# Layer-1 attention: score tiles handled in pairs, with most row sums of the exponentials moved from ScalarE to VectorE

A Trainium2 kernel in raw Bass, reviewed for correctness before it was run.

## The reference

~~~python
import numpy as np
import jax
import jax.numpy as jnp
def _softmax(x, axis=-1):
    return jax.nn.softmax(x, axis=axis)
def _gelu(x):
    return jax.nn.gelu(x, approximate=True)
def _silu(x):
    return jax.nn.silu(x)
def _sigmoid(x):
    return jax.nn.sigmoid(x)
def _layernorm(x, axis=-1, eps=1e-05):
    m = jnp.mean(x, axis=axis, keepdims=True)
    v = jnp.var(x, axis=axis, keepdims=True)
    return (x - m) / jnp.sqrt(v + eps)
def _scatter_add(tgt, idx, src, axis=0):
    return tgt.at[idx].add(src)
def _segment_sum(src, seg, n):
    return jax.ops.segment_sum(src, seg, n)
kernel_name = 'mk_prb_d2_jaxref_r8_741ee9'
def setup_inputs(seed: int=0):
    np.random.seed(seed)
    _w = jnp.asarray
    def _L0_attn_setup():
        import jax, jax.numpy as jnp
        import numpy as np
        NUM_HEADS = 16
        def _heads(t, B, N, H, hd):
            return t.reshape(B, N, H, hd).transpose(0, 2, 1, 3)
        key = jax.random.key(seed)
        ks = jax.random.split(key, 9)
        B, N, D = (2, 256, 128)
        w = 0.02
        return {'x': jax.random.normal(ks[0], (B, N, D), dtype=jnp.float32), 'wq': jax.random.normal(ks[1], (D, D), dtype=jnp.float32) * w, 'bq': jax.random.normal(ks[2], (D,), dtype=jnp.float32) * w, 'wk': jax.random.normal(ks[3], (D, D), dtype=jnp.float32) * w, 'bk': jax.random.normal(ks[4], (D,), dtype=jnp.float32) * w, 'wv': jax.random.normal(ks[5], (D, D), dtype=jnp.float32) * w, 'bv': jax.random.normal(ks[6], (D,), dtype=jnp.float32) * w, 'wo': jax.random.normal(ks[7], (D, D), dtype=jnp.float32) * w, 'bo': jax.random.normal(ks[8], (D,), dtype=jnp.float32) * w}
    _L0_attn_in = _L0_attn_setup()
    def _L0_ffn_setup():
        import jax, jax.numpy as jnp
        import numpy as np
        B, T, C, I, E = (4, 256, 128, 352, 7)
        def _swiglu(h, w1, w2, w3):
            return jax.nn.silu(h @ w1.T) * (h @ w3.T) @ w2.T
        key = jax.random.key(seed)
        ks = jax.random.split(key, 9)
        sc_c = 1.0 / np.sqrt(C)
        sc_i = 1.0 / np.sqrt(I)
        return {'x': jax.random.normal(ks[0], (B, T, C), jnp.float32), 'router_w': jax.random.normal(ks[1], (E, C), jnp.float32) * sc_c, 'routing_bias': jnp.zeros((E,), jnp.float32), 'sw1': jax.random.normal(ks[2], (I, C), jnp.float32) * sc_c, 'sw2': jax.random.normal(ks[3], (C, I), jnp.float32) * sc_i, 'sw3': jax.random.normal(ks[4], (I, C), jnp.float32) * sc_c, 'ew1': jax.random.normal(ks[5], (E, I, C), jnp.float32) * sc_c, 'ew2': jax.random.normal(ks[6], (E, C, I), jnp.float32) * sc_i, 'ew3': jax.random.normal(ks[7], (E, I, C), jnp.float32) * sc_c}
    _L0_ffn_in = _L0_ffn_setup()
    def _L1_attn_setup():
        import math
        import jax, jax.numpy as jnp
        import numpy as np
        N_HEADS = 16
        D_EMBED = 128
        key = jax.random.key(seed)
        ks = jax.random.split(key, 5)
        b, l, d = (2, 256, D_EMBED)
        return {'x': jax.random.normal(ks[0], (b, l, d), dtype=jnp.float32), 'w_in': jax.random.normal(ks[1], (3 * d, d), dtype=jnp.float32) * 0.02, 'b_in': jax.random.normal(ks[2], (3 * d,), dtype=jnp.float32) * 0.02, 'w_out': jax.random.normal(ks[3], (d, d), dtype=jnp.float32) * 0.02, 'b_out': jax.random.normal(ks[4], (d,), dtype=jnp.float32) * 0.02}
    _L1_attn_in = _L1_attn_setup()
    def _L1_ffn_setup():
        import jax, jax.numpy as jnp
        import numpy as np
        INPUT_SIZE = 128
        OUTPUT_SIZE = 128
        key = jax.random.key(seed)
        kx, kt, kp, ktn, kpn = jax.random.split(key, 5)
        x = jax.random.normal(kx, (8, 256, INPUT_SIZE), dtype=jnp.float32)
        theta = jax.random.normal(kt, (INPUT_SIZE, OUTPUT_SIZE), dtype=jnp.float32) * 0.02
        phi = jax.random.normal(kp, (INPUT_SIZE, OUTPUT_SIZE), dtype=jnp.float32) * 0.02
        theta_noise = jax.random.normal(ktn, (INPUT_SIZE, OUTPUT_SIZE), dtype=jnp.float32) * 0.01
        phi_noise = jax.random.normal(kpn, (INPUT_SIZE, OUTPUT_SIZE), dtype=jnp.float32) * 0.01
        return {'x': x, 'theta': theta, 'phi': phi, 'theta_noise': theta_noise, 'phi_noise': phi_noise}
    _L1_ffn_in = _L1_ffn_setup()
    _d = {'L0_attn_x': _L0_attn_in['x'], 'L0_attn_wq': _L0_attn_in['wq'], 'L0_attn_bq': _L0_attn_in['bq'], 'L0_attn_wk': _L0_attn_in['wk'], 'L0_attn_bk': _L0_attn_in['bk'], 'L0_attn_wv': _L0_attn_in['wv'], 'L0_attn_bv': _L0_attn_in['bv'], 'L0_attn_wo': _L0_attn_in['wo'], 'L0_attn_bo': _L0_attn_in['bo'], 'L0_ffn_router_w': _L0_ffn_in['router_w'], 'L0_ffn_routing_bias': _L0_ffn_in['routing_bias'], 'L0_ffn_sw1': _L0_ffn_in['sw1'], 'L0_ffn_sw2': _L0_ffn_in['sw2'], 'L0_ffn_sw3': _L0_ffn_in['sw3'], 'L0_ffn_ew1': _L0_ffn_in['ew1'], 'L0_ffn_ew2': _L0_ffn_in['ew2'], 'L0_ffn_ew3': _L0_ffn_in['ew3'], 'L1_attn_w_in': _L1_attn_in['w_in'], 'L1_attn_b_in': _L1_attn_in['b_in'], 'L1_attn_w_out': _L1_attn_in['w_out'], 'L1_attn_b_out': _L1_attn_in['b_out'], 'L1_ffn_theta': _L1_ffn_in['theta'], 'L1_ffn_phi': _L1_ffn_in['phi'], 'L1_ffn_theta_noise': _L1_ffn_in['theta_noise'], 'L1_ffn_phi_noise': _L1_ffn_in['phi_noise']}
    _x0 = _d['L0_attn_x']
    _d['L0_attn_x'] = jax.random.normal(jax.random.fold_in(jax.random.key(seed), 1), (4, 1024, 128), dtype=_x0.dtype)
    del _x0
    return _d
def reference(L0_attn_x, L0_attn_wq, L0_attn_bq, L0_attn_wk, L0_attn_bk, L0_attn_wv, L0_attn_bv, L0_attn_wo, L0_attn_bo, L0_ffn_router_w, L0_ffn_routing_bias, L0_ffn_sw1, L0_ffn_sw2, L0_ffn_sw3, L0_ffn_ew1, L0_ffn_ew2, L0_ffn_ew3, L1_attn_w_in, L1_attn_b_in, L1_attn_w_out, L1_attn_b_out, L1_ffn_theta, L1_ffn_phi, L1_ffn_theta_noise, L1_ffn_phi_noise):
    def _L0_attn_ref(x, wq, bq, wk, bk, wv, bv, wo, bo):
        import jax, jax.numpy as jnp
        import numpy as np
        NUM_HEADS = 16
        def _heads(t, B, N, H, hd):
            return t.reshape(B, N, H, hd).transpose(0, 2, 1, 3)
        B, N, D = x.shape
        H = NUM_HEADS
        hd = D // H
        q = _heads(x @ wq.T + bq, B, N, H, hd)
        k = _heads(x @ wk.T + bk, B, N, H, hd)
        v = _heads(x @ wv.T + bv, B, N, H, hd)
        q2 = jnp.sum(q * q, axis=-1)
        k2 = jnp.sum(k * k, axis=-1)
        qk = jnp.einsum('bhid,bhjd->bhij', q, k)
        d2 = jnp.maximum(q2[..., :, None] + k2[..., None, :] - 2.0 * qk, 1e-12)
        attn = jax.nn.softmax(-jnp.sqrt(d2), axis=-1)
        out = jnp.einsum('bhij,bhjd->bhid', attn, v)
        out = out.transpose(0, 2, 1, 3).reshape(B, N, D)
        return out @ wo.T + bo
    def _L0_ffn_ref(x, router_w, routing_bias, sw1, sw2, sw3, ew1, ew2, ew3):
        import jax, jax.numpy as jnp
        import numpy as np
        B, T, C, I, E = (4, 256, 128, 352, 7)
        def _swiglu(h, w1, w2, w3):
            return jax.nn.silu(h @ w1.T) * (h @ w3.T) @ w2.T
        b, t, c = x.shape
        shared_out = _swiglu(x, sw1, sw2, sw3)
        logits = jnp.clip(x @ router_w.T + routing_bias, -50.0, 50.0)
        probs = jax.nn.sigmoid(logits)
        num_switched = 1
        topk_probs, topk_idx = jax.lax.top_k(probs, num_switched)
        topk_probs = jnp.clip(topk_probs, 1e-08, 1.0 - 1e-08)
        xf = x.reshape(-1, c)
        sel = topk_idx.reshape(-1)
        p = topk_probs.reshape(-1)
        switched = jnp.zeros_like(xf)
        n_experts = ew1.shape[0]
        for e in range(n_experts):
            y = _swiglu(xf, ew1[e], ew2[e], ew3[e])
            w = jnp.where(sel == e, p, 0.0)
            switched = switched + w[:, None] * y
        switched = switched.reshape(b, t, c)
        total_weight = 0.5 + topk_probs.sum(axis=-1)
        total_weight = jnp.clip(total_weight[..., None] + 1e-08, 0.5, 2.0)
        return 0.5 / total_weight * shared_out + switched / total_weight
    def _L1_attn_ref(x, w_in, b_in, w_out, b_out):
        import math
        import jax, jax.numpy as jnp
        import numpy as np
        N_HEADS = 16
        D_EMBED = 128
        b, l, d = x.shape
        h = N_HEADS
        scale = 1.0 / math.sqrt(d // h)
        x_proj = (x @ w_in.T + b_in).reshape(b, l, h, -1)
        q, k, v = jnp.split(x_proj, 3, axis=-1)
        att = jnp.einsum('blhd,bmhd->blmh', q, k) * scale
        att = jax.nn.softmax(att, axis=2)
        opt = jnp.einsum('blmh,blhd->blhd', att, v).reshape(b, l, d)
        return opt @ w_out.T + b_out
    def _L1_ffn_ref(x, theta, phi, theta_noise, phi_noise):
        import jax, jax.numpy as jnp
        import numpy as np
        INPUT_SIZE = 128
        OUTPUT_SIZE = 128
        real = jnp.einsum('bti,io->bto', x, jnp.cos(theta + theta_noise))
        imag = jnp.einsum('bti,io->bto', x, jnp.sin(phi + phi_noise))
        return jnp.sqrt(real * real + imag * imag)
    x = L0_attn_x
    xn = _layernorm(x, axis=-1)
    x = x + _L0_attn_ref(xn, L0_attn_wq, L0_attn_bq, L0_attn_wk, L0_attn_bk, L0_attn_wv, L0_attn_bv, L0_attn_wo, L0_attn_bo) + _L0_ffn_ref(xn, L0_ffn_router_w, L0_ffn_routing_bias, L0_ffn_sw1, L0_ffn_sw2, L0_ffn_sw3, L0_ffn_ew1, L0_ffn_ew2, L0_ffn_ew3)
    xn = _layernorm(x, axis=-1)
    x = x + _L1_attn_ref(xn, L1_attn_w_in, L1_attn_b_in, L1_attn_w_out, L1_attn_b_out) + _L1_ffn_ref(xn, L1_ffn_theta, L1_ffn_phi, L1_ffn_theta_noise, L1_ffn_phi_noise)
    return x
_drawn_inputs = setup_inputs
def setup_inputs(seed=0):
    import zlib
    import numpy as np
    out = dict(_drawn_inputs(seed))
    spreads = {'L0_ffn_routing_bias': (0.0, 0.1)}
    factors = {'L0_attn_wq': 8.0,
     'L0_attn_bq': 8.0,
     'L0_attn_wk': 8.0,
     'L0_attn_bk': 8.0,
     'L0_attn_wv': 8.0,
     'L0_attn_bv': 8.0,
     'L0_attn_wo': 8.0,
     'L0_attn_bo': 2.966,
     'L1_attn_b_in': 8.0,
     'L1_attn_b_out': 3.105,
     'L1_ffn_theta': 8.0,
     'L1_ffn_theta_noise': 8.0}
    for name, (base, spread) in spreads.items():
        noise = np.random.default_rng([zlib.crc32(name.encode()), seed]).standard_normal(out[name].shape)
        drawn = base * np.exp(spread * noise) if base else spread * noise
        out[name] = jnp.asarray(drawn.astype(out[name].dtype))
    for name, factor in factors.items():
        out[name] = (out[name] * factor).astype(out[name].dtype)
    return out
~~~

## The kernel before

This version passed the check below.

Parts that the change does not touch are left out, as marked.

~~~python
from contextlib import ExitStack, contextmanager
import concourse.bass as bass
import numpy as np
from concourse import mybir
F32 = mybir.dt.float32
BF16 = mybir.dt.bfloat16
I32 = mybir.dt.int32
U32 = mybir.dt.uint32
ALU = mybir.AluOpType
ACT = mybir.ActivationFunctionType
AX = mybir.AxisListType.X
P = 128
B, N, D = 4, 1024, 128
H = 16
HD = D // H
NT = N // P
HEADS = B * H
GROUP = 4
GROUPS = HEADS // GROUP
E, I = 7, 352
NE = E + 1
ICH = [(0, 128), (128, 128), (256, 96)]
EPS = 1e-5
VW = HD + 1
PAIRS = [(0, 0), (0, 1), (1, 0), (1, 1), (0, 2), (2, 0)]
SUM_ROW = len(PAIRS) * HD
ROWS = SUM_ROW + 6
KROWS = 72
SCALE1 = float(1.0 / np.sqrt(HD))
BOUND = [900.0, 80.0]
JOBS = 5
TILES = GROUPS * JOBS
SHARED = B * NT
PLACES = TILES - SHARED
assert PLACES >= SHARED + E - 1
IP = 3 * P
PACKS = {
# ... lines 38 to 43 left out
TWO_PI = [6.28125, 0.0019350051879882812, 3.0199159819e-07]
MAGIC = 12582912.0
@contextmanager
def phase_semaphores(nc):
    sems = []
    def take(name):
        sems.append(nc.alloc_semaphore(name=name))
# ... lines 51 to 66 left out
def wait_alone(eng, sem, value, passed):
    eng.wait_ge(sem, value)
    eng.sem_inc(passed, 1)
def bcast(ap, axis, n):
    return ap.unsqueeze(axis).to_broadcast([*ap.shape[:axis], n, *ap.shape[axis:]])
def load_constants(nc, ctx, early, d, R):
    sb = lambda n, s, t=F32: ctx.enter_context(nc.sbuf_tensor(n, s, t))
    sb_early = lambda n, s, t=F32: early.enter_context(nc.sbuf_tensor(n, s, t))
# ... lines 75 to 89 left out
    with phase_semaphores(nc) as take, ExitStack() as own:
        tmp = lambda n, s, t=F32: own.enter_context(nc.sbuf_tensor(n, s, t))
# ... lines 92 to 113 left out
        def _(dve):
# ... lines 115 to 134 left out
            nc.vector.tensor_scalar(ang[:, :, :], ang[:, :, :], 3.1415925, -3.1415925,
                                    ALU.min, ALU.max).then_inc(reduced, 1)
            dve.wait_ge(loaded, 64)
            chain.step(nc.vector.tensor_scalar(R["bq0s"][:], R["bq0"][:], -2.0, None, ALU.mult))
# ... lines 139 to 146 left out
def prepare(nc, d, R, layer):
    first = layer == 0
    L = str(layer)
    is_last = lambda b: isinstance(b, int) and b == B - 1
    with phase_semaphores(nc) as take, ExitStack() as ctx:
        sb = lambda n, s, t=F32: ctx.enter_context(nc.sbuf_tensor(n + L, s, t))
        ps = lambda n, s: ctx.enter_context(nc.psum_tensor(n + L, s, F32))
        sem = lambda n: take("p_" + n + L)
        X, WT = R["X"], R["WT"]
# ... lines 156 to 192 left out
        def inputs_in(eng, b):
            alone = isinstance(b, int) and b == 0
            eng.wait_ge(in_first if alone else in_rest,
                        16 * (1 if first else 2 + GROUP * (1 if alone else B - 1)))
        tiles = lambda name, lo, hi: d[name][lo * N:hi * N, :].rearrange("(t p) c -> p t c", p=P)
        @block.sync
        def _(sp):
            for lo, hi, done in ((0, 1, in_first), (1, B, in_rest)):
                span = slice(lo * NT, hi * NT)
                if not first and lo:
                    sp.wait_ge(yr_ready, 1)
                sp.dma_start(X[:, span, :], tiles("x", lo, hi)).then_inc(done, 16)
                if not first:
                    sp.dma_start(ysh[:, span, :], tiles("yg", lo, hi)).then_inc(done, 16)
                    for u in range(lo * GROUP, hi * GROUP):
                        b, g = divmod(u, GROUP)
# ... lines 209 to 243 left out
        def _(pe):
# ... lines 245 to 255 left out
            def batch(b):
                pe.wait_ge(xt_ready, 2 * b) if first else pe.wait_ge(mix_out, 4 * b)
                for t in range(NT):
                    pe.wait_ge(xn_ready, NT * b + t + 1)
# ... lines 260 to 312 left out
            pe.wait_ge(top_ready, 1)
            nc.tensor.transpose(pK[0:1, 0:64], top[:], R["ident"][0:64, 0:64]).then_inc(turned, 1)
        @block.scalar
        def _(act):
            def keep_attention(b):
                for half in range(2):
                    cols = slice(half * 512, (half + 1) * 512)
                    act.wait_ge(att_p, NT * b + 4 * (half + 1))
                    cp = nc.scalar.activation(att[:, cols], pX[:, cols], ACT.Copy)
                cp.then_inc(att_ready, 1)
# ... lines 323 to 327 left out
            def batch(b):
# ... lines 329 to 332 left out
                for half in range(2):
                    cols = slice(half * 512, (half + 1) * 512)
                    act.wait_ge(xt_p, NT * b + 4 * (half + 1))
                    nc.scalar.activation(xt[:, cols], pX[:, cols], ACT.Copy).then_inc(xt_ready, 1)
                q_bias, q_scale = (R["bq0s"], -2.0) if first else (R["bq1"], 1.0)
# ... lines 338 to 340 left out
                act.wait_ge(stored, 16 * n_stores * b)
                nc.scalar.activation(qp[:, 0, :], pQ[:], ACT.Identity, bias=q_bias[:], scale=q_scale).then_inc(qk_f, 1)
                act.wait_ge(k_p, b + 1)
                act.wait_ge(kp_ready, b)
                nc.scalar.activation(kf[:], pK[:], ACT.Identity, bias=R["bk" + L][:])
                nc.scalar.activation(kp[:, 0, :], pK[:], ACT.Identity, bias=R["bk" + L][:]).then_inc(qk_f, 1)
                if not first and not is_last(b):
                    keep_attention(b + 1)
# ... lines 349 to 403 left out
        def _(dve):
# ... lines 405 to 409 left out
            BEGIN_STEPS, STEPS = 3, (5 if first else 2)
            x_of = lambda b, t: X[:, bass.ds(b * NT + t, 1), :].rearrange("p o c -> p (o c)")
            col = lambda tile, b, t: tile[:, bass.ds(b * NT + t, 1), :].rearrange("p o c -> p (o c)")
            def add_experts(b):
                inputs_in(dve, b)
                for y, k, added in ((ysh, 0, sh_added), (yro, 1, ro_added)):
                    if k == 1:
                        dve.wait_ge(yr_ready, b + 1)
                    for t in range(NT):
                        weight = WT[:, bass.ds(b * NT + t, 1), k:k + 1].rearrange("p o c -> p (o c)")
                        add = nc.vector.scalar_tensor_tensor(out=x_of(b, t), in0=col(y, b, t), scalar=weight,
                                                             in1=x_of(b, t), op0=ALU.mult, op1=ALU.add)
                    add.then_inc(added, 1)
                    dve.wait_ge(added, b + 1)
            def begin(b):
# ... lines 425 to 428 left out
                if not first:
# ... lines 430 to 434 left out
                    dve.wait_ge(wo_added, b + 1)
                    nc.vector.tensor_tensor(xb, xb, bcast(R["bo0"][:], 1, NT), ALU.add).then_inc(x_ready, 1)
                    wait_alone(dve, x_ready, b + 1, passed)
                for t in range(NT):
# ... lines 439 to 444 left out
                begins.wait()
                nc.vector.tensor_scalar(mv[:, :, 1], mv[:, :, 1], EPS, None, ALU.add).then_inc(var_ready, 1)
                dve.wait_ge(std_ready, b + 1)
                begins.step(nc.vector.reciprocal(rstd[:], rstd[:]))
# ... lines 449 to 456 left out
            def batch(b):
# ... lines 458 to 474 left out
                else:
                    nc.vector.tensor_tensor(R["V1"][:, bass.ds(b * NT, NT), :],
                                            pV[:].rearrange("p (t c) -> p t c", c=D),
                                            bcast(R["bv1"][:], 1, NT), ALU.add).then_inc(v_out, 1)
                gm = R["gmax"][:, bass.ds(b + layer * B, 1)]
                if not is_last(b):
                    begin(b + 1)
                if first:
                    dve.wait_ge(route_p, b + 1)
                    nc.vector.tensor_tensor(R["LG"][:, bass.ds(b * NT, NT), :],
                                            pK[:, 0:64].rearrange("p (t e) -> p t e", e=8)[:, :, 0:E],
                                            bcast(R["rb"][:], 1, NT), ALU.add).then_inc(route_out, 1)
                    dve.wait_ge(sum_out, b + 1)
                    chain.step(nc.vector.tensor_tensor(sumr[:], sums[:], sump[:, 0, :], ALU.subtract))
# ... lines 489 to 493 left out
                else:
                    wait_alone(dve, sum_p, b + 1, passed)
                    nc.vector.tensor_reduce(gm, pQ[0:64, :], axis=AX, op=ALU.max).then_inc(sum_out, 1)
                    dve.wait_ge(mix_out, 4 * b + 4)
                    dve.wait_ge(mag_used, b)
                    nc.vector.tensor_tensor(mag[:, :, :], ri[:, :, 0, :], ri[:, :, 1, :], ALU.add).then_inc(pow_ready, 1)
                    dve.wait_ge(mag_ready, b + 1)
                    xb = X[:, bass.ds(b * NT, NT), :]
                    nc.vector.tensor_tensor(xb, xb, mag[:, :, :], ALU.add).then_inc(mag_used, 1)
                assert chain.count == STEPS, chain.count
            each_batch(dve, batch, begin)
# ... lines 505 to 507 left out
            nc.vector.tensor_reduce(top[:], R["gmax"][:, layer * B:(layer + 1) * B], axis=AX,
                                    op=ALU.max).then_inc(top_ready, 1)
            dve.wait_ge(turned, 1)
            chain.step(nc.vector.tensor_reduce(over[:], pK[0:1, 0:64], axis=AX, op=ALU.max))
# ... lines 512 to 516 left out
def route(nc, d, R):
    TOK = B * NT
    with phase_semaphores(nc) as take, ExitStack() as ctx:
        sb = lambda n, s, t=F32: ctx.enter_context(nc.sbuf_tensor("r_" + n, s, t))
# ... lines 521 to 528 left out
        rank_p = ctx.enter_context(nc.psum_tensor("r_rank", [P, TOK * E], F32))
        count_p = ctx.enter_context(nc.psum_tensor("r_count", [P, TOK * E], F32))
# ... lines 531 to 533 left out
        OH, WT = R["LG"], R["WT"]
        @block.sync
        def _(sp):
            for tile, name in ((tri, "tri"), (ones, "all_ones"), (marks, "marks"), (slots, "slots")):
                sp.dma_start(tile[:], d[name]).then_inc(loaded, 16)
        @block.tensor
        def _(pe):
# ... lines 541 to 546 left out
        def _(dve):
# ... lines 548 to 550 left out
            chain.step(nc.vector.memset(R["expert"][:], 0))
            nc.vector.tensor_scalar(OH[:, :, :], OH[:, :, :], -50.0, 50.0, ALU.max, ALU.min).then_inc(clipped, 1)
            dve.wait_ge(e_ready, 1)
            chain.step(nc.vector.tensor_scalar(pr[:, :, :], pr[:, :, :], 1.0, None, ALU.add))
# ... lines 555 to 624 left out
        def _(act):
            act.wait_ge(clipped, 1)
            nc.scalar.activation(pr[:, :, :], OH[:, :, :], ACT.Exp, scale=-1.0).then_inc(e_ready, 1)
CH = 8
RING = 3
# ... lines 630 to 640 left out
HIDDEN_AT = [(2, 2), (2, 6), (3, 2)]
ROUND = ring_uses(True, True)
CYCLE = len(ROUND)
assert CYCLE % RING == 0 and len(HIDDEN_AT) == (JOBS + 1) // 2
FIRST, LAST = ring_uses(True, False), ring_uses(False, True)
ALONE = [u for u in ROUND if u[0] != "qk"]
ALONE = [u for u in ALONE if u[0] in ("tokens", "up")] + [u for u in ALONE if u[0] in ("hidden", "down")]
def attention0(nc, d, R):
    layer, L = 0, "0"
    SLOTS = 2
    with phase_semaphores(nc) as take, ExitStack() as ctx:
        sb = lambda n, s, t=F32: ctx.enter_context(nc.sbuf_tensor(n + L, s, t))
        ps = lambda n, s: ctx.enter_context(nc.psum_tensor(n + L, s, F32))
        sem = lambda n: take("a0_" + n)
        S = [sb(f"scores{i}", [P, CH * N]) for i in range(GROUP)]
# ... lines 656 to 684 left out
        Q, K = 0, 1
        CHG = GROUP * CH
# ... lines 687 to 705 left out
        def pv(pe, group, place, j):
            if j == 0:
                pe.wait_ge(val_in[place], 16 * (group + 1))
                if place >= 2:
                    pe.wait_ge(att_ready, GROUP * group + place - 1)
                pe.wait_ge(exp_done, GROUP * group + place + 1)
            for c in range(4):
                mm = nc.tensor.matmul(pvb[place % 2][32 * c:32 * c + VW, 0:256], val[place][:, j, :],
# ... lines 714 to 752 left out
        def keep_tokens(dve, uses, base):
            tile = filled(dve, uses, base, ("tokens", 0))
            nc.vector.tensor_copy(xjt[:], tile[:, 0:JOBS * P]).then_inc(ring_free, 1)
        def keep_up(dve, uses, base, v):
            for j in range(JOBS):
                tile = filled(dve, uses, base, ("up", j))
                nc.vector.tensor_copy(h1[:, j, :], tile[:, 0:I]).then_inc(h1_done, 1)
                dve.wait_ge(h1_done, JOBS * v + j + 1)
                nc.vector.tensor_tensor(gate[:, j, 0:I], h1[:, j, :], tile[:, 512:512 + I],
                                        ALU.mult).then_inc(ring_free, 1)
        def tanh(act, uses, base):
            act.wait_ge(ring_free, count(uses, base, ("up", JOBS - 1)))
            nc.scalar.activation(h1[:, :, :], h1[:, :, :], ACT.Tanh, scale=0.5).then_inc(tanh_done, 1)
        def hidden(pool, v):
            pool.wait_ge(tanh_done, v + 1)
            nc.gpsimd.tensor_tensor(h1[:, :, :], h1[:, :, :], gate[:, :, 0:I], ALU.mult).then_inc(part_done, 1)
            pool.wait_ge(part_done, v + 1)
            nc.gpsimd.tensor_tensor(gate[:, :, 0:I], gate[:, :, 0:I], h1[:, :, :], ALU.add).then_inc(hid_done, 1)
        def turn_hidden(pe, uses, base, v, i, **ago):
            pe.wait_ge(hid_done, v + 1)
# ... lines 773 to 841 left out
        def keep_distances(dve, uses, base, now, place, j):
# ... lines 843 to 845 left out
            nc.vector.tensor_scalar(S[place][:, j * N:(j + 1) * N], tile[:], 1e-12, None,
                                    ALU.max).then_inc(ring_free, 1)
        def dve_round(dve, base, ahead, now):
            uses = ring_uses(ahead is not None, now is not None)
# ... lines 850 to 876 left out
        def general(eng, which):
# ... lines 878 to 881 left out
            with eng.Fori(0, GROUPS) as u:
                with eng.Fori(0, GROUP) as h:
# ... lines 884 to 897 left out
                    for i in range(NT) if which in ("pe", "act", "dve") else ():
                        k = n * NT + i
                        if which == "pe":
                            if i == 0:
                                eng.wait_ge(g_in, 32 * (n + 1))
                            eng.wait_ge(g_att, k + 1)
                            for half in range(2):
                                cols = slice(half * 512, (half + 1) * 512)
                                mm = nc.tensor.matmul(ring[0][:, cols], stk[0][:, Q, i * P:(i + 1) * P],
                                                      stk[0][:, K, cols], start=True, stop=True)
                            mm.then_inc(g_s, 1)
                            eng.wait_ge(g_exp, k + 1)
                            for j in range(CH):
                                mm = nc.tensor.transpose(ring[1][:, j * P:(j + 1) * P],
                                                         S[0][:, j * P:(j + 1) * P], R["ident"][:])
                            mm.then_inc(g_turn, 1)
# ... lines 914 to 918 left out
                        if which == "dve":
                            eng.wait_ge(g_s, k + 1)
                            nc.vector.tensor_scalar(S[0][:, 0:N], ring[0][:], 1e-12, None,
                                                    ALU.max).then_inc(g_copied, 1)
                            eng.wait_ge(g_root, k + 1)
                            nc.vector.tensor_reduce(mcol[:], S[0][:, 0:N], axis=AX, op=ALU.min).then_inc(g_max, 1)
                            eng.wait_ge(g_turn, k + 1)
                            nc.vector.tensor_copy(S[1][:, 0:N], ring[1][:]).then_inc(g_pt, 1)
                            eng.wait_ge(g_pv, k + 1)
                            nc.vector.reciprocal(rden[:, 0, 0:1], pvb[0][:, HD:VW]).then_inc(g_rd, 1)
# ... lines 929 to 933 left out
                        if which == "act":
                            eng.wait_ge(g_copied, k + 1)
                            nc.scalar.activation(S[0][:, 0:N], S[0][:, 0:N], ACT.Sqrt).then_inc(g_root, 1)
                            eng.wait_ge(g_max, k + 1)
                            nc.scalar.activation(S[0][:, 0:N], S[0][:, 0:N], ACT.Exp, bias=mcol[:],
                                                 scale=-1.0).then_inc(g_exp, 1)
        def jobs_alone(eng, which):
            uses, n = ALONE, len(ALONE)
            if which == "sp":
                load_jobs(eng, 0)
                eng.wait_ge(placed, 16 * B * NT)
                with eng.Fori(1, GROUPS) as v:
                    eng.wait_ge(ring_free, count(uses, n * (v - 1), ("tokens", 0)))
                    load_jobs(eng, v)
            if which == "pool":
                place_tokens(eng)
                eng.sem_inc(y_free, 1)
                with eng.Fori(0, GROUPS) as v:
                    hidden(eng, v)
                    store_jobs(eng, uses, n * v, v)
            if which == "pe":
                eng.wait_ge(w_in, 32)
                eng.wait_ge(g_att, NT * HEADS + 1)
                def tiles(v):
                    turn_tokens(eng, uses, n * v, v, ago=1)
                    up(eng, uses, n * v, v, ago=1)
                    for i in range(len(HIDDEN_AT)):
                        turn_hidden(eng, uses, n * v, v, i, ago=1)
                    down(eng, uses, n * v, v, ago=1)
                tiles(0)
                eng.wait_ge(w_rest, 16)
                with eng.Fori(1, GROUPS) as v:
                    tiles(v)
            if which == "act":
                with eng.Fori(0, GROUPS) as v:
                    tanh(eng, uses, n * v)
            if which == "dve":
                with eng.Fori(0, GROUPS) as v:
                    keep_tokens(eng, uses, n * v)
                    keep_up(eng, uses, n * v, v)
# ... lines 974 to 984 left out
        def _(sp):
# ... lines 986 to 994 left out
            def fast(sp):
# ... lines 996 to 998 left out
                for place in range(SLOTS, GROUP):
                    sp.wait_ge(ring_full, count(ROUND, 0, ("qk", place - SLOTS, CH - 1)))
                    load(0, place)
                with sp.Fori(1, GROUPS) as u:
                    for place in range(GROUP):
                        before = u - 1 if place < SLOTS else u
                        sp.wait_ge(ring_full, count(ROUND, CYCLE * before,
                                                    ("qk", (place - SLOTS) % GROUP, CH - 1)))
# ... lines 1007 to 1013 left out
        def _(pool):
# ... lines 1015 to 1017 left out
            def fast(pool):
# ... lines 1019 to 1022 left out
                place_tokens(pool)
                with pool.Fori(0, GROUPS - 1) as u:
                    for place in range(GROUP):
                        pool.wait_ge(pv_done, CHG * u + (place + 1) * CH)
# ... lines 1027 to 1032 left out
                store_out(pool, GROUPS - 1)
                store_jobs(pool, LAST, CYCLE * GROUPS, GROUPS - 1)
            by_guard(pool, "pool", fast)
        @block.tensor
        def _(pe):
            def fast(pe):
                pe.wait_ge(cleared, 2)
                pe.wait_ge(w_in, 32)
                pe_round(pe, 0, 0, None)
                pe.wait_ge(ring_free, CYCLE)
                pe.sem_inc(ring_full, CYCLE - len(FIRST))
                pe.wait_ge(w_rest, 16)
                with pe.Fori(0, GROUPS - 1) as u:
                    pe_round(pe, CYCLE * (u + 1), u + 1, u)
                pe_round(pe, CYCLE * GROUPS, None, GROUPS - 1)
            by_guard(pe, "pe", fast)
        @block.vector
        def _(dve):
            nc.vector.memset(gate[:, :, I:IP], 0.0).then_inc(zeroed, 1)
            for i in range(SLOTS):
                nc.vector.memset(stk[i][:].rearrange("r s t -> r (s t)").bitcast(F32), 0.0).then_inc(zeroed, 1)
            def fast(dve):
                for i in range(2):
                    nc.vector.memset(pvb[i][:], 0.0).then_inc(cleared, 1)
                dve_round(dve, 0, 0, None)
                dve.wait_ge(ring_free, len(FIRST))
                dve.sem_inc(ring_free, CYCLE - len(FIRST))
                with dve.Fori(0, GROUPS - 1) as u:
                    dve_round(dve, CYCLE * (u + 1), u + 1, u)
                dve_round(dve, CYCLE * GROUPS, None, GROUPS - 1)
            by_guard(dve, "dve", fast)
        @block.scalar
        def _(act):
            def fast(act):
                with act.Fori(0, GROUPS) as u:
                    for place in range(GROUP):
                        act.wait_ge(ring_free, count(ROUND, CYCLE * u, ("qk", place, CH - 1)))
                        nc.scalar.activation(S[place][:], S[place][:], ACT.Sqrt).then_inc(root_done, 1)
                    for place in range(GROUP):
                        if place == 2:
                            tanh(act, ROUND, CYCLE * u)
                        act.wait_ge(root_done, GROUP * u + place + 1)
                        nc.scalar.activation(S[place][:], S[place][:], ACT.Exp, scale=-1.0).then_inc(exp_done, 1)
            by_guard(act, "act", fast)
def attention1(nc, d, R):
    RING1, PAIR = 4, 2 * GROUP
    with phase_semaphores(nc) as take, ExitStack() as ctx:
        sb = lambda n, s, t=F32: ctx.enter_context(nc.sbuf_tensor("a1_" + n, s, t))
        sem = lambda n: take("a1_" + n)
        stk = [sb(f"stk{i}", [KROWS, 2, N], BF16) for i in range(GROUP)]
        den = [sb(f"den{i}", [P, GROUP, NT]) for i in range(2)]
        wsum = [sb(f"wsum{i}", [P, GROUP, NT]) for i in range(2)]
        top, neg = sb("top", [P, 1]), sb("neg", [P, 1])
        ring = [ctx.enter_context(nc.psum_tensor(f"a1_ring{i}", [P, N], F32)) for i in range(RING1)]
        stk_in = [sem(f"stk_in{i}") for i in range(GROUP)]
        qk_done, exp_done, inv_done, w_done, v_done = (
            sem(n) for n in ("qk_done", "exp_done", "inv_done", "w_done", "v_done"))
        zeroed = sem("zeroed")
        g_in, g_s, g_max, g_neg, g_exp, g_inv, g_w, g_v = (
            sem("g_" + n) for n in ("in", "s", "max", "neg", "exp", "inv", "w", "v"))
        block = ctx.enter_context(nc.Block())
        Q, K = 0, 1
        CHP = PAIR * NT
        def load(sp, n, place, done):
            sp.dma_start(stk[place][0:SUM_ROW], d["stack1"][bass.ds(n, 1), :, 0:SUM_ROW, :]
                         .rearrange("o s r t -> (o r) s t")).then_inc(done, 16)
        def scores(out, place, i):
            for half in range(2):
                cols = slice(half * 512, (half + 1) * 512)
                mm = nc.tensor.matmul(out[:, cols], stk[place][:, Q, i * P:(i + 1) * P],
                                      stk[place][:, K, cols], start=True, stop=True)
            return mm
        def weigh(dve, b, column, side, count, inv_sem, w_sem, v_sem):
            nc.vector.reciprocal(wsum[side][:], den[side][:]).then_inc(inv_sem, 1)
            dve.wait_ge(inv_sem, count)
            nc.vector.tensor_tensor(wsum[side][:], wsum[side][:], den[side][:], ALU.mult).then_inc(w_sem, 1)
            dve.wait_ge(w_sem, count)
            vals = R["V1"][:, bass.ds(b * NT, NT), bass.ds(column, GROUP * HD)].rearrange(
                "p t (h e) -> p t h e", e=HD)
            for h in range(GROUP):
                mul = nc.vector.tensor_tensor(vals[:, :, h, :], vals[:, :, h, :],
                                              bcast(wsum[side][:, h, :], 2, HD), ALU.mult)
            mul.then_inc(v_sem, 1)
        def general(eng, which):
            if which == "dve":
                eng.sem_inc(g_v, 1)
            with eng.Fori(0, B) as b:
                with eng.Fori(0, GROUP) as g:
                    u = b * GROUP + g
                    for h in range(GROUP):
                        n = u * GROUP + h
                        if which == "sp":
                            eng.wait_ge(g_v, u + 1)
                            load(eng, n, h, g_in)
                        for i in range(NT):
                            k = n * NT + i
                            if which == "pe":
                                if i == 0:
                                    eng.wait_ge(g_in, 16 * GROUP * (u + 1))
                                if h == 0 and i == 0:
                                    eng.wait_ge(g_v, u + 1)
                                elif i or h:
                                    eng.wait_ge(g_exp, k)
                                scores(ring[0], h, i).then_inc(g_s, 1)
                            if which == "dve":
                                eng.wait_ge(g_s, k + 1)
                                nc.vector.tensor_reduce(top[:], ring[0][:], axis=AX, op=ALU.max).then_inc(g_max, 1)
                                eng.wait_ge(g_max, k + 1)
                                nc.vector.tensor_scalar(neg[:], top[:], -SCALE1, None, ALU.mult).then_inc(g_neg, 1)
                                eng.wait_ge(g_exp, k + 1)
                            if which == "act":
                                eng.wait_ge(g_neg, k + 1)
                                nc.scalar.activation(ring[0][:], ring[0][:], ACT.Exp, scale=SCALE1, bias=neg[:],
                                                     accum_out=den[0][:, h, i:i + 1]).then_inc(g_exp, 1)
                    if which == "dve":
                        weigh(eng, b, g * GROUP * HD, 0, u + 1, g_inv, g_w, g_v)
        def by_guard(eng, which, fast):
            flag = eng.value_load(R["flag"][0:1, 1:2], min_val=0, max_val=1)
            with eng.If(flag != 0):
                general(eng, which)
            with eng.Else():
                fast(eng)
        @block.sync
        def _(sp):
            sp.wait_ge(zeroed, GROUP)
            def fast(sp):
                for place in range(GROUP):
                    load(sp, place, place, stk_in[place])
                with sp.Fori(1, GROUPS) as u:
                    for place in range(GROUP):
                        sp.wait_ge(qk_done, GROUP * NT * (u - 1) + (place + 1) * NT)
                        load(sp, u * GROUP + place, place, stk_in[place])
            by_guard(sp, "sp", fast)
        @block.tensor
        def _(pe):
            def heads(body, start):
                for h in range(PAIR):
                    pe.wait_ge(stk_in[h % GROUP], 16 * (2 * body + h // GROUP + 1))
                    for i in range(NT):
                        k = body * CHP + h * NT + i
                        if not start or h * NT + i >= RING1:
                            pe.wait_ge(exp_done, k - RING1 + 1)
                        scores(ring[(h * NT + i) % RING1], h % GROUP, i).then_inc(qk_done, 1)
            def fast(pe):
                heads(0, True)
                with pe.Fori(1, HEADS // PAIR) as body:
                    heads(body, False)
            by_guard(pe, "pe", fast)
        @block.scalar
        def _(act):
            def heads(body, start):
                for h in range(PAIR):
                    side = h // GROUP
                    if h % GROUP == 0 and not start:
                        act.wait_ge(v_done, 2 * (body - 1) + side + 1)
                    for i in range(NT):
                        k = body * CHP + h * NT + i
                        act.wait_ge(qk_done, k + 1)
                        tile = ring[(h * NT + i) % RING1]
                        nc.scalar.activation(tile[:], tile[:], ACT.Exp, scale=SCALE1,
                                             accum_out=den[side][:, h % GROUP, i:i + 1]).then_inc(exp_done, 1)
            def fast(act):
                heads(0, True)
                with act.Fori(1, HEADS // PAIR) as body:
                    heads(body, False)
            by_guard(act, "act", fast)
        @block.vector
        def _(dve):
            for i in range(GROUP):
                nc.vector.memset(stk[i][:].rearrange("r s t -> r (s t)").bitcast(F32), 0.0).then_inc(zeroed, 1)
            def fast(dve):
                with dve.Fori(0, B) as b:
                    with dve.Fori(0, 2) as half:
                        for side in range(2):
                            u = b * 4 + half * 2 + side
                            dve.wait_ge(exp_done, GROUP * NT * (u + 1))
                            weigh(dve, b, half * 2 * GROUP * HD + side * GROUP * HD, side, u + 1,
                                  inv_done, w_done, v_done)
            by_guard(dve, "dve", fast)
def finish(nc, d, R):
    with phase_semaphores(nc) as take, ExitStack() as ctx:
        sb = lambda n, s, t=F32: ctx.enter_context(nc.sbuf_tensor(n, s, t))
        ps = lambda n, s: ctx.enter_context(nc.psum_tensor(n, s, F32))
        sem = lambda n: take(n)
        V1 = R["V1"]
        att = [sb(f"fatt{i}", [P, N]) for i in range(2)]
        pT = [ps(f"fpT{i}", [P, N]) for i in range(2)]
        pO = [ps(f"fpO{i}", [P, N]) for i in range(2)]
        turned, att_ready, wo_done, added, summed, out_done = (
            sem(n) for n in ("f_turned", "f_att_ready", "f_wo_done", "f_added", "f_summed", "f_out_done"))
        block = ctx.enter_context(nc.Block())
        @block.sync
        def _(sp):
            for b in range(B):
                sp.wait_ge(summed, b + 1)
                sp.dma_start(d["out"][b * N:(b + 1) * N, :].rearrange("(t p) c -> p t c", p=P),
                             R["X"][:, b * NT:(b + 1) * NT, :]).then_inc(out_done, 16)
            sp.wait_ge(out_done, 16 * B)
        @block.tensor
        def _(pe):
            for b in range(B):
                if b >= 2:
                    pe.wait_ge(att_ready, 2 * (b - 1))
                for t in range(NT):
                    nc.tensor.transpose(pT[b % 2][:, t * P:(t + 1) * P], V1[:, b * NT + t, :],
                                        R["ident"][:]).then_inc(turned, 1)
                if b >= 2:
                    pe.wait_ge(added, b - 1)
                pe.wait_ge(att_ready, 2 * (b + 1))
                for t in range(NT):
                    mm = nc.tensor.matmul(pO[b % 2][:, t * P:(t + 1) * P], att[b % 2][:, t * P:(t + 1) * P],
                                          R["wo1"][:], start=True, stop=True)
                mm.then_inc(wo_done, 1)
        @block.scalar
        def _(act):
            for b in range(B):
                if b >= 2:
                    act.wait_ge(wo_done, b - 1)
                for half in range(2):
                    cols = slice(half * 512, (half + 1) * 512)
                    act.wait_ge(turned, NT * b + 4 * (half + 1))
                    nc.scalar.activation(att[b % 2][:, cols], pT[b % 2][:, cols], ACT.Copy).then_inc(att_ready, 1)
        @block.vector
        def _(dve):
            for b in range(B):
                xb = R["X"][:, b * NT:(b + 1) * NT, :]
                dve.wait_ge(wo_done, b + 1)
                nc.vector.tensor_tensor(xb, xb, pO[b % 2][:].rearrange("p (t c) -> p t c", c=D),
                                        ALU.add).then_inc(added, 1)
                dve.wait_ge(added, b + 1)
                nc.vector.tensor_tensor(xb, xb, bcast(R["bo1"][:], 1, NT), ALU.add).then_inc(summed, 1)
def build(nc, d):
    with ExitStack() as ctx:
        R = {}
        with ExitStack() as own:
            load_constants(nc, ctx, own, d, R)
            for name, shape in (("X", [P, B * NT, D]), ("LG", [P, B * NT, E])):
                R[name] = own.enter_context(nc.sbuf_tensor(name + "_0", shape, F32))
# ... lines 1271 to 1273 left out
        for name in ("X", "V1"):
            R[name] = ctx.enter_context(nc.sbuf_tensor(name + "_1", [P, B * NT, D], F32))
# ... lines 1276 to 1278 left out
def kernel(L0_attn_x, L0_attn_wq, L0_attn_bq, L0_attn_wk, L0_attn_bk, L0_attn_wv, L0_attn_bv,
# ... lines 1280 to 1289 left out
    w2 = np.concatenate([np.asarray(L0_ffn_sw2)[None], np.asarray(L0_ffn_ew2)])
    w13 = np.stack([w1, w3], axis=1).transpose(0, 3, 1, 2)
    w2c = np.zeros((NE, 3 * P, D), np.float32)
    w2c[:, :I] = w2.transpose(0, 2, 1)
# ... lines 1294 to 1298 left out
    arrays = {
# ... lines 1300 to 1313 left out
        "tri": np.triu(np.ones((P, P), np.float32), 1), "all_ones": np.ones((P, P), np.float32),
        "marks": np.repeat(P * np.arange(B * NT, dtype=np.float32)[None], P, axis=0),
        "slots": np.arange(PLACES, dtype=np.float32)[None],
        "desc": np.repeat(np.arange(E, 0, -1, dtype=np.float32)[None], P, axis=0),
    }
    for pack, kinds in PACKS.items():
        for kind, widths in kinds.items():
            arrays[f"{pack}_{kind}"] = np.concatenate([arrays.pop(n) for n in widths], axis=1)
    arrays = {n: np.ascontiguousarray(a) for n, a in arrays.items()}
    nc = bacc.Bacc("TRN2", target_bir_lowering=False, num_devices=1)
    d = {n: nc.dram_tensor(f"in_{n}", a.shape, F32, kind="ExternalInput").ap() for n, a in arrays.items()}
    for layer in "01":
        d["stack" + layer] = nc.dram_tensor("stack" + layer, (HEADS, 2, ROWS, N), BF16, kind="Internal").ap()
    for n in ("xg", "yg"):
        d[n] = nc.dram_tensor(n, (TILES * P, D), F32, kind="Internal").ap()
    d["v0"] = nc.dram_tensor("v0", (HEADS, P, NT * VW), F32, kind="Internal").ap()
    d["att0"] = nc.dram_tensor("att0", (GROUPS, N, GROUP * HD), F32, kind="Internal").ap()
    d["out"] = nc.dram_tensor("out", (B * N, D), F32, kind="ExternalOutput").ap()
# ... lines 1332 to 1335 left out
~~~

## The change

The second layer's attention needs only the softmax row sums, which ScalarE produced one [128, 1024] tile at a time through `accum_out`. The rewrite views PSUM as two rings of four banks, so that one exponential covers two query tiles. For three of each head's four pairs the exponentials go to SBUF buffers `E`, and VectorE sums them with `tensor_reduce`. The fourth pair keeps the in-place exponential with `accum_out`, which splits the load between the two engines.

~~~diff
--- before.py
+++ after.py
@@ -1074,26 +1074,28 @@
                         act.wait_ge(root_done, GROUP * u + place + 1)
                         nc.scalar.activation(S[place][:], S[place][:], ACT.Exp, scale=-1.0).then_inc(exp_done, 1)
             by_guard(act, "act", fast)
 def attention1(nc, d, R):
-    RING1, PAIR = 4, 2 * GROUP
+    RING1, HALF = 2, 2 * GROUP
+    PAIRS1, SUMMED = NT // 2, 3
     with phase_semaphores(nc) as take, ExitStack() as ctx:
         sb = lambda n, s, t=F32: ctx.enter_context(nc.sbuf_tensor("a1_" + n, s, t))
         sem = lambda n: take("a1_" + n)
         stk = [sb(f"stk{i}", [KROWS, 2, N], BF16) for i in range(GROUP)]
         den = [sb(f"den{i}", [P, GROUP, NT]) for i in range(2)]
         wsum = [sb(f"wsum{i}", [P, GROUP, NT]) for i in range(2)]
         top, neg = sb("top", [P, 1]), sb("neg", [P, 1])
-        ring = [ctx.enter_context(nc.psum_tensor(f"a1_ring{i}", [P, N], F32)) for i in range(RING1)]
+        E = [sb(f"exp{i}", [P, 2, N]) for i in range(SUMMED)]
+        ring = [ctx.enter_context(nc.psum_tensor(f"a1_ring{i}", [P, 2 * N], F32)) for i in range(RING1)]
+        first_tile = ring[0][:, 0:N]
         stk_in = [sem(f"stk_in{i}") for i in range(GROUP)]
-        qk_done, exp_done, inv_done, w_done, v_done = (
-            sem(n) for n in ("qk_done", "exp_done", "inv_done", "w_done", "v_done"))
+        qk_done, exp_done, summed, inv_done, w_done, v_done = (
+            sem(n) for n in ("qk_done", "exp_done", "summed", "inv_done", "w_done", "v_done"))
         zeroed = sem("zeroed")
         g_in, g_s, g_max, g_neg, g_exp, g_inv, g_w, g_v = (
             sem("g_" + n) for n in ("in", "s", "max", "neg", "exp", "inv", "w", "v"))
         block = ctx.enter_context(nc.Block())
         Q, K = 0, 1
-        CHP = PAIR * NT
         def load(sp, n, place, done):
             sp.dma_start(stk[place][0:SUM_ROW], d["stack1"][bass.ds(n, 1), :, 0:SUM_ROW, :]
                          .rearrange("o s r t -> (o r) s t")).then_inc(done, 16)
         def scores(out, place, i):
@@ -1132,18 +1134,18 @@
                                 if h == 0 and i == 0:
                                     eng.wait_ge(g_v, u + 1)
                                 elif i or h:
                                     eng.wait_ge(g_exp, k)
-                                scores(ring[0], h, i).then_inc(g_s, 1)
+                                scores(first_tile, h, i).then_inc(g_s, 1)
                             if which == "dve":
                                 eng.wait_ge(g_s, k + 1)
-                                nc.vector.tensor_reduce(top[:], ring[0][:], axis=AX, op=ALU.max).then_inc(g_max, 1)
+                                nc.vector.tensor_reduce(top[:], first_tile, axis=AX, op=ALU.max).then_inc(g_max, 1)
                                 eng.wait_ge(g_max, k + 1)
                                 nc.vector.tensor_scalar(neg[:], top[:], -SCALE1, None, ALU.mult).then_inc(g_neg, 1)
                                 eng.wait_ge(g_exp, k + 1)
                             if which == "act":
                                 eng.wait_ge(g_neg, k + 1)
-                                nc.scalar.activation(ring[0][:], ring[0][:], ACT.Exp, scale=SCALE1, bias=neg[:],
+                                nc.scalar.activation(first_tile, first_tile, ACT.Exp, scale=SCALE1, bias=neg[:],
                                                      accum_out=den[0][:, h, i:i + 1]).then_inc(g_exp, 1)
                     if which == "dve":
                         weigh(eng, b, g * GROUP * HD, 0, u + 1, g_inv, g_w, g_v)
         def by_guard(eng, which, fast):
@@ -1165,36 +1167,48 @@
             by_guard(sp, "sp", fast)
         @block.tensor
         def _(pe):
             def heads(body, start):
-                for h in range(PAIR):
+                for h in range(HALF):
                     pe.wait_ge(stk_in[h % GROUP], 16 * (2 * body + h // GROUP + 1))
                     for i in range(NT):
-                        k = body * CHP + h * NT + i
-                        if not start or h * NT + i >= RING1:
-                            pe.wait_ge(exp_done, k - RING1 + 1)
-                        scores(ring[(h * NT + i) % RING1], h % GROUP, i).then_inc(qk_done, 1)
+                        pair = body * HALF * PAIRS1 + h * PAIRS1 + i // 2
+                        if i % 2 == 0 and (not start or h * PAIRS1 + i // 2 >= RING1):
+                            pe.wait_ge(exp_done, pair - RING1 + 1)
+                        tile = ring[(h * PAIRS1 + i // 2) % RING1]
+                        scores(tile[:, (i % 2) * N:(i % 2 + 1) * N], h % GROUP, i).then_inc(qk_done, 1)
             def fast(pe):
                 heads(0, True)
-                with pe.Fori(1, HEADS // PAIR) as body:
+                with pe.Fori(1, HEADS // HALF) as body:
                     heads(body, False)
             by_guard(pe, "pe", fast)
         @block.scalar
         def _(act):
             def heads(body, start):
-                for h in range(PAIR):
+                for h in range(HALF):
                     side = h // GROUP
                     if h % GROUP == 0 and not start:
                         act.wait_ge(v_done, 2 * (body - 1) + side + 1)
-                    for i in range(NT):
-                        k = body * CHP + h * NT + i
-                        act.wait_ge(qk_done, k + 1)
-                        tile = ring[(h * NT + i) % RING1]
-                        nc.scalar.activation(tile[:], tile[:], ACT.Exp, scale=SCALE1,
-                                             accum_out=den[side][:, h % GROUP, i:i + 1]).then_inc(exp_done, 1)
+                    for pair in range(PAIRS1):
+                        tiles = body * HALF * NT + h * NT + 2 * pair
+                        tile = ring[(h * PAIRS1 + pair) % RING1]
+                        if pair < SUMMED:
+                            if not start or h:
+                                act.wait_ge(summed, SUMMED * (body * HALF + h - 1) + pair + 1)
+                            act.wait_ge(qk_done, tiles + 2)
+                            exp = nc.scalar.activation(E[pair][:].rearrange("p a n -> p (a n)"), tile[:],
+                                                       ACT.Exp, scale=SCALE1)
+                        else:
+                            for a in range(2):
+                                half = tile[:, a * N:(a + 1) * N]
+                                act.wait_ge(qk_done, tiles + a + 1)
+                                exp = nc.scalar.activation(
+                                    half, half, ACT.Exp, scale=SCALE1,
+                                    accum_out=den[side][:, h % GROUP, 2 * pair + a:2 * pair + a + 1])
+                        exp.then_inc(exp_done, 1)
             def fast(act):
                 heads(0, True)
-                with act.Fori(1, HEADS // PAIR) as body:
+                with act.Fori(1, HEADS // HALF) as body:
                     heads(body, False)
             by_guard(act, "act", fast)
         @block.vector
         def _(dve):
@@ -1204,9 +1218,16 @@
                 with dve.Fori(0, B) as b:
                     with dve.Fori(0, 2) as half:
                         for side in range(2):
                             u = b * 4 + half * 2 + side
-                            dve.wait_ge(exp_done, GROUP * NT * (u + 1))
+                            for h in range(GROUP):
+                                n = u * GROUP + h
+                                for pair in range(SUMMED):
+                                    dve.wait_ge(exp_done, n * PAIRS1 + pair + 1)
+                                    nc.vector.tensor_reduce(den[side][:, h, 2 * pair:2 * pair + 2], E[pair][:],
+                                                            axis=AX, op=ALU.add).then_inc(summed, 1)
+                            dve.wait_ge(exp_done, GROUP * PAIRS1 * (u + 1))
+                            dve.wait_ge(summed, GROUP * SUMMED * (u + 1))
                             weigh(dve, b, half * 2 * GROUP * HD + side * GROUP * HD, side, u + 1,
                                   inv_done, w_done, v_done)
             by_guard(dve, "dve", fast)
 def finish(nc, d, R):
~~~

## The check

The check is the build for the chip, then a run in the instruction-level simulator with its race detector on. The run must end, and the outputs must be finite and agree with the reference within bounds. The ways it can end:

A. it passes
B. a data race: two accesses to the same memory (SBUF, PSUM or DRAM) that nothing orders, a PSUM bank conflict among them
C. a semaphore race: a wait that different increments can meet, or an increment or clear that is not ordered with a wait and can change what the wait sees
D. deadlock or hang: instructions wait on each other for ever, whether the build finds the cycle, the simulator stops, or the run times out
E. NaN or inf turns up in an output or on the way
F. wrong values: finite, but they differ from the reference by more than the check allows
G. a read of memory that was never written or still holds another tile's data, or an access out of bounds
H. the build refuses the kernel: no space, an operand or instruction that the hardware rules do not allow, or a check of the builder such as low-precision accumulation
I. the chip stops the program with an error

## The review, before the run

**PSUM ring.** Two tiles of [128, 2048] F32 take 8 KiB each, which is four banks. Together they fill the 16 KiB that four 4 KiB tiles filled before. Each matmul writes 512 columns at a multiple of 512, so one whole bank.

PE and ACT pick the slot with `(h * PAIRS1 + i // 2) % RING1` and `(h * PAIRS1 + pair) % RING1`. A body holds 8·4 = 32 pairs, which is even, so parity carries across trips. PE waits `exp_done >= pair - 1` before the first half of a pair, which means pair − 2, the slot's last user, is finished. At body 0 the first wait is pair 2 on value 1.

**Bank conflicts.** For pairs 0–2 ACT waits `qk_done >= tiles + 2`, so both halves are complete before it reads four banks. For pair 3 it waits `tiles + a + 1`. Half 0 may be processed while PE writes half 1, which lies in the slot's other two banks. PE meanwhile can only run ahead into the other slot.

**`exp_done` counts.** There is one increment per pair, four per head and 256 in all. Pair 3 increments only on its second activation. ACT finishes in order, and the passing code already signals on the last of several ACT operations (`cp.then_inc(att_ready, 1)`). VectorE waits `n * PAIRS1 + pair + 1` with n = 4u + h, which is exactly the pair it reads. The group wait `GROUP * PAIRS1 * (u + 1)` = 16(u + 1) covers pair 3 of all four heads.

**`E` reuse.** ACT writes `E[pair]` for head n after `summed >= 3(n − 1) + pair + 1`, which is VectorE's sum of the same buffer for head n − 1. At body 1, h = 0, pair 0 the value is 3·7 + 1 = 22, matching head 7. Head 0 skips the wait because nothing has used the buffers.

**`den`, the place that deserves the least trust.** Two engines now write it. VectorE writes columns 0:2, 2:4 and 4:6 of a head, and ACT writes columns 6 and 7, so the bytes are disjoint. Before `weigh`, VectorE waits on `exp_done` for ACT's columns and on `GROUP * SUMMED * (u + 1)` = 12(u + 1) for its own writes. That closes the same-engine read-after-write, which the Trainium skill's "VectorE: DVE Perf Modes" page says the pipeline drain does not cover.

Reuse of a side by ACT is held by `v_done >= 2 * (body - 1) + side + 1`, the weigh of u − 2. VectorE's own overwrite follows `dve.wait_ge(w_sem, count)` of that weigh.

**Deadlock.** ACT at head n needs VectorE only for head n − 1's first three sums and for the weigh two groups back. VectorE at the end of group u needs head 4u + 3's pair 3, which ACT runs without a further wait on VectorE. At head 4, pair 0, ACT wants `summed` 10, while VectorE reaches 12 before it waits for `exp_done` 16. There is no cycle. `qk_done` stays at eight per head, so the stack loads pace as before.

**Semaphore ownership.** `qk_done` comes only from PE, `exp_done` only from ACT and `summed` only from VectorE.

**Build.** `E` adds 24 KiB per partition. This phase holds X and V1 (32 KiB), the stacks (16 KiB) and the constants, while attention 0 holds 128 KiB of scores beside its constants. An ACT read of 2048 PSUM elements is under the 4K limit on the skill's "ScalarE: Activation LUTs" page. The reduction takes [P, 2, N] to [P, 2] in F32. The local `E` shadows the expert count, which `attention1` does not use. No use of `PAIR` or `CHP` is left. The `general` branch uses `first_tile`, an access pattern with the old tile's shape.

**Uninitialised data and numerics.** Every `E` element and every `den` column is written before it is read. The exponential has the same scale and guard as before, and the sums stay F32. `weigh` forms reciprocal(den)·den, so summation order hardly shows in the output.

Residual doubt is a race-detector or builder rule about the split `den` or the four-bank operand.

A 0.90, B 0.03, C 0.01, D 0.01, E 0.01, F 0.01, G 0.01, H 0.02, I 0.00

Forecast: A

## The result

The version passed the check.

## Which parts matter

Each of these was run through the same check:

- the change without its part at lines 1136 to 1139 (from `scores(ring[0], h, i).then_inc(g_s, 1)`) of the kernel before: passed the check

## Why

The change holds because every buffer that changes hands in the fast path has a counted wait in the unit that its semaphore now counts. Apart from the full run and the one left-out part, the slips below were not run.

**PSUM slots.** `exp_done` now counts pairs, and PE waits for it in pairs: `pe.wait_ge(exp_done, pair - RING1 + 1)`. With `RING1` = 2, pair 2 waits for 1, which is the end of pair 0, the last user of the same slot. A body holds 32 pairs, so the slot parity carries over each trip. ACT reads a whole slot only after `act.wait_ge(qk_done, tiles + 2)`. A wait for `tiles + 1` would have let it read two banks that PE could still be writing.

**Fourth pair.** Its two activations signal once, through `exp.then_inc(exp_done, 1)` after the loop over `a`. That keeps four increments per head. Placed inside the loop, it would give five, and VectorE would pass its waits too early from head 1 on.

**`E`.** ACT overwrites `E[pair]` only after `act.wait_ge(summed, SUMMED * (body * HALF + h - 1) + pair + 1)`. For head 1, pair 0, this is 1, the first sum of head 0. VectorE reads only after `dve.wait_ge(exp_done, n * PAIRS1 + pair + 1)`.

**Group wait.** The old amount `GROUP * NT * (u + 1)` is 32 for u = 0, while a group now raises `exp_done` by 16. In VectorE's code this wait stands before the reductions of group 1. In ACT's code, head 5 pair 0 waits for `summed` 13, the first of those reductions. With the old amount VectorE would wait for ACT's head 7 with `summed` at 12, and ACT would wait for VectorE. The new `GROUP * PAIRS1 * (u + 1)` avoids this.

**`den` and `wsum`.** VectorE fills columns 0 to 5 of each head and ACT fills 6 and 7. Before `weigh`, `dve.wait_ge(summed, GROUP * SUMMED * (u + 1))` orders VectorE's own sums, and the `exp_done` wait orders ACT's. Without the `summed` wait the reciprocal could read VectorE's last columns with nothing ordering them. The reuse of `wsum[side]` is ordered through ACT. `exp_done` reaches 16(u + 1) only after ACT passed `2 * (body - 1) + side + 1`, so the multiply of group u − 2 has finished.

**General branch.** The left-out part restores two uses of `ring[0]`. For `scores` this changes nothing, since `out[:, cols]` touches columns 0 to 1023 either way. For `tensor_reduce` it widens the maximum to 2048 columns, half of which this branch does not write. The run still passed.

That fits a check that takes the fast branch. On a chip, a maximum over stale finite values could shift the exponentials, and `weigh` would largely cancel the shift unless a row sum underflowed to zero. So no run above shows that `first_tile` in the reduction is needed or tested.

**What the values do not settle.** `weigh` multiplies `reciprocal(den)` by `den`, which is about 1 for any finite, nonzero sum whose reciprocal neither overflows nor underflows. The comparison with the reference is therefore a weak test of the row sums. Their correctness rests on reading the column indices, and their ordering on the waits and the race detector.

## On a chip

The Trainium skill's "PSUM — Partial Sum Buffer" page says that two engines in one bank and quadrant at once raise a hardware error, so on a chip the four-bank read depends on the `qk_done` and `exp_done` waits under real timing. Whether moving the sums to VectorE is faster there rests on nothing shown.

## The review in hindsight

The forecast was right. The deciding step was restating each `exp_done` count in pairs and checking it with numbers: "The group wait `GROUP * PAIRS1 * (u + 1)` = 16(u + 1) covers pair 3 of all four heads." That closes one likely failure, a group wait left in the old units. Naming the two-writer `den` as the weakest place, and tying it to the `summed` wait before `weigh`, was also sound.

There are three small gaps. The review noted that summation order "hardly shows in the output", but did not add that the values then barely test `den` at all. It did not follow the reuse of `wsum[side]`, which is ordered through ACT's `v_done` wait and the later `exp_done` wait. It accepted `first_tile` in the general branch by its shape, without asking whether the check reaches that branch. The left-out run fits a check that takes the fast branch.

## What to carry to other kernels

When a semaphore's unit changes, here from one tile to one pair, recompute every wait on it, and follow each buffer that passes between engines in both directions. When VectorE itself produces part of an operand it later reads, look for a wait on its own completion, since program order on that engine does not make the read safe. A pass says little about a guarded branch unless the check is known to take it: with part of the change to the general branch left out the check still passed, so such a branch has to be checked by reading or by a run that is known to take it.
